# A change to a kernel

A Trainium2 kernel in Tile for eight cores. Each change is traced through the code before it is run; then its result is given, and at the end why.

## The inputs

From the reference program:

~~~python
kernel_name = 'mk_prb_d1_jaxref_r4_10e0ce'
~~~

The reference program's inputs, by name, type and shape, before any split over the cores:

~~~text
L0_attn_x: bfloat16 [2, 2048, 256]
L0_attn_W_in: bfloat16 [256, 1024]
L0_attn_conv_w: bfloat16 [512, 4]
L0_attn_conv_b: bfloat16 [512]
L0_attn_W_x: bfloat16 [512, 96]
L0_attn_W_dt: bfloat16 [64, 512]
L0_attn_b_dt: bfloat16 [512]
L0_attn_A_log: bfloat16 [512, 16]
L0_attn_D: bfloat16 [512]
L0_attn_W_out: bfloat16 [512, 256]
L0_ffn_ln1_g: bfloat16 [256]
L0_ffn_ln1_b: bfloat16 [256]
L0_ffn_ln2_g: bfloat16 [256]
L0_ffn_ln2_b: bfloat16 [256]
L0_ffn_wq: bfloat16 [256, 256]
L0_ffn_bq: bfloat16 [256]
L0_ffn_wk: bfloat16 [256, 256]
L0_ffn_bk: bfloat16 [256]
L0_ffn_wv: bfloat16 [256, 256]
L0_ffn_bv: bfloat16 [256]
L0_ffn_wo: bfloat16 [256, 256]
L0_ffn_bo: bfloat16 [256]
L0_ffn_gate_w: bfloat16 [256, 8]
L0_ffn_gate_b: bfloat16 [8]
L0_ffn_w1: bfloat16 [8, 256, 1024]
L0_ffn_b1: bfloat16 [8, 1024]
L0_ffn_w2: bfloat16 [8, 1024, 256]
L0_ffn_b2: bfloat16 [8, 256]
~~~

## The kernel

This version passes the check below.

~~~python
from contextlib import ExitStack
import concourse.bass as bass
from concourse import mybir
from concourse.kernels.custom_comms import collective
from concourse.kernels.custom_comms.operand import DstId, remote_transfer
from concourse.kernels.custom_comms.subchip_allgather import NODE, plan
from concourse.libnrt import PhysicalAddress
ACT = mybir.ActivationFunctionType
ALU = mybir.AluOpType
AX = mybir.AxisListType
BF = mybir.dt.bfloat16
F32 = mybir.dt.float32
I32 = mybir.dt.int32
I16 = mybir.dt.int16
U32 = mybir.dt.uint32
EPS = 1e-5
ALPHA2 = 3.75 * 3.75
QUADS = [[0, 1, 2, 3], [4, 5, 6, 7]]
NBLK = 12
def input_shard_spec():
    return {
        "L0_attn_x": ("core_a", None, None),
        "L0_attn_W_dt": (None, ("core_b", "hbm")),
        "L0_attn_b_dt": (("core_b", "hbm"),),
        "L0_attn_A_log": (("core_b", "hbm"), None),
        "L0_attn_D": (("core_b", "hbm"),),
    }
def kernel(tc, ins, outs):
    nc = tc.nc
    P = {k.replace("L0_attn_", "a_").replace("L0_ffn_", "f_"): v for k, v in ins.items()}
    V, S, G, T, SY = nc.vector, nc.scalar, nc.gpsimd, nc.tensor, nc.sync
    with ExitStack() as es:
        p0 = es.enter_context(tc.tile_pool(name="p0", bufs=1))
        att = es.enter_context(tc.tile_pool(name="att", bufs=1))
        ps = es.enter_context(tc.tile_pool(name="ps", bufs=1, space=bass.MemoryType.PSUM))
        mb = es.enter_context(tc.tile_pool(name="mb", bufs=1))
        st_es = ExitStack()
        st = st_es.enter_context(tc.tile_pool(name="st", bufs=1))
        def SP(nm):
            return ps.tile([128, 2, 512], F32, name=nm, tag="S", bufs=2)
        def MP(shape, dt=F32, nm="m"):
            return ps.tile(shape, dt, name=nm, tag="m", bufs=1)
        def YP(shape, dt=F32, nm="y"):
            return ps.tile(shape, dt, name=nm, tag="y", bufs=2)
        def quad_exchange(out, src_of):
            same = plan(4, 0) == plan(4, 1)
            with tc.collective(replica_groups=[list(range(8))], shared_outs=[out], sems=2) as tcc:
                passed = tcc.remote_sem_update_broadcast(tcc.sems[1]).ins
                for arm in tc.SwitchCoreId([mybir.EngineType.Pool], n=NODE if same else 4 * NODE):
                    me = plan(4, arm.node_id_4 & 1)[arm.pa.phys]
                    transfers = []
                    for d, w in enumerate(me.writes):
                        pa = PhysicalAddress.from_phys(w.dst)
                        transfers.append(remote_transfer(dst_ids=[DstId(rid=pa.rid, pnc=pa.pnc)], dma_engine_mask=w.engines,
                                                         remote_sem=tcc.sems[0].sem, src=src_of(d), dst=out[:, me.rank, :]))
                    tcc.remote_dma_fused(transfers)
                tcc.wait_inc(tcc.sems[0], 16, acquire=[out])
                tcc.wait_inc(tcc.sems[1], passed.remote_sem_inc(), acquire=[out])
        ET = mybir.EngineType
        m1 = ExitStack()
        m1.enter_context(tc.manual_schedule(engines={ET.DVE, ET.Activation, ET.PE}))
        x = P["a_x"]
        def wload(nm, src, pool, eng, n):
            t = pool.tile([128, 2, n], BF, name=nm)
            eng.dma_start(out=t[:], in_=src.rearrange("(k p) f -> p k f", p=128))
            return t
        def vecload(nm, src, n, eng, pool=p0):
            tb = pool.tile([128, n], BF, name=nm + "b")
            eng.dma_start(out=tb[:], in_=src[:].rearrange("(k p) -> p k", p=128))
            tf = pool.tile([128, n], F32, name=nm)
            return tb, tf
        wq = wload("wq", P["f_wq"][:, :], st, S, 256)
        wk = wload("wk", P["f_wk"][:, :], st, S, 256)
        c4 = SY.partition_id() % 4
        xo = p0.tile([128, 4, 256], BF, name="xo")
        SY.dma_start(out=xo[:], in_=x[0, bass.ds(c4 * 512, 512), :].rearrange("(t p) f -> p t f", p=128))
        xh = st.tile([3, 256], BF, name="xh")
        SY.dma_start(out=xh[:], in_=x[0, bass.ds((c4 * 512 + 2045) % 2048, 3), :])
        win = wload("win", P["a_W_in"][:, :], st, SY, 1024)
        cwb = st.tile([128, 2048], BF, name="cwb")
        SY.dma_start(out=cwb[:], in_=P["a_conv_w"][:, :].rearrange("c j -> (c j)").unsqueeze(0).to_broadcast([128, 2048]))
        g1b, g1 = vecload("g1", P["f_ln1_g"], 2, S)
        b1b, b1v = vecload("b1v", P["f_ln1_b"], 2, S)
        bq_pad = p0.tile([128, 4], BF, name="bq_pad")
        V.memset(bq_pad[:], 0.0)
        for j in range(4):
            S.dma_start(out=bq_pad[32 * j + 1:32 * j + 17, :], in_=P["f_bq"][:].rearrange("(g j d) -> j d g", g=4, j=4)[j])
        cvb_b, cvb = vecload("cvb", P["a_conv_b"], 4, S)
        wx = st.tile([128, 4, 96], BF, name="wx")
        S.dma_start(out=wx[:], in_=P["a_W_x"][:, :].rearrange("(k p) f -> p k f", p=128))
        wv = wload("wv", P["f_wv"][:, :], st, SY, 256)
        bv_bc = p0.tile([128, 256], BF, name="bv_bc")
        SY.dma_start(out=bv_bc[:], in_=P["f_bv"][:].unsqueeze(0).to_broadcast([128, 256]))
        wdt = st.tile([64, 128], BF, name="wdt")
        SY.dma_start(out=wdt[:], in_=P["a_W_dt"][:, :])
        Dv_b, Dv = vecload("Dv", P["a_D"], 1, SY)
        bdt_b, bdt = vecload("bdt", P["a_b_dt"], 1, SY)
        alog_b = p0.tile([128, 16], BF, name="alog_b")
        SY.dma_start(out=alog_b[:], in_=P["a_A_log"][:, :])
        bo_bc = p0.tile([128, 256], BF, name="bo_bc")
        SY.dma_start(out=bo_bc[:], in_=P["f_bo"][:].unsqueeze(0).to_broadcast([128, 256]))
        wout = p0.tile([128, 4, 256], BF, name="wout")
        wo_pad = p0.tile([128, 4, 256], BF, name="wo_pad")
        gb_bc = p0.tile([128, 8], BF, name="gb_bc")
        gwb = p0.tile([128, 2, 8], BF, name="gwb")
        b1e = p0.tile([128, 1024], BF, name="b1e")
        b2e = p0.tile([128, 256], BF, name="b2e")
        ident = p0.tile([128, 128], BF, name="ident")
        identf = p0.tile([128, 128], F32, name="identf")
        onesf = p0.tile([128, 128], F32, name="onesf")
        onesb = p0.tile([128, 128], BF, name="onesb")
        V.memset(onesb[:], 1.0)
        V.memset(onesf[:], 1.0)
        G.affine_select(out=ident[:], in_=onesb[:], compare_op=ALU.is_equal, fill=0.0, base=0, pattern=[[-1, 128]], channel_multiplier=1)
        epst = p0.tile([128, 1], F32, name="epst")
        V.memset(epst[:], EPS)
        tiny = p0.tile([128, 1], F32, name="tiny")
        V.memset(tiny[:], 1e-6)
        jk = p0.tile([128, 1], F32, name="jk")
        S.activation(jk[:], epst[:], ACT.Sqrt)
        av0 = ps.tile([128, 256], F32, name="av0")
        V.memset(av0[:], 0.0)
        wqp = st.tile([128, 2, 4, 128], BF, name="wqp")
        wkp = st.tile([128, 2, 4, 128], BF, name="wkp")
        V.memset(wqp[:], 0.0)
        V.memset(wkp[:], 0.0)
        hm = st.tile([3, 4], F32, name="hm")
        hmo = st.tile([3, 1], F32, name="hmo")
        aux1 = p0.tile([128, 1], F32, name="aux1")
        bmask = st.tile([128, 128], BF, name="bmask")
        self4 = p0.tile([128, 4], F32, name="self4")
        bsum4 = p0.tile([128, 4], BF, name="bsum4")
        xnh = st.tile([128, 256], BF, name="xnh")
        for t_ in (aux1, bmask, self4, bsum4, xnh):
            G.memset(t_[:], 0.0)
        for j in range(4):
            r = slice(32 * j, 32 * j + 32)
            G.memset(aux1[32 * j:32 * j + 1, :], 1.0)
            G.memset(bmask[r, r], ALPHA2)
            G.memset(self4[32 * j:32 * j + 1, j:j + 1], 1.0)
            G.memset(bsum4[r, j:j + 1], 1.0)
        G.memset(hm[:], 1.0)
        G.memset(hm[:, 0:1], 0.0)
        pg4 = G.partition_id() % 4
        G.tensor_copy(hmo[:], hm[:, bass.ds(pg4, 1)])
        wu = ps.tile([128, 2, 128], F32, name="wu", tag="y", bufs=2)
        for i in range(60):
            T.matmul(wu[:, i % 2, :], lhsT=ident[:], rhs=ident[:], start=True, stop=True)
        stt = st.tile([128, 21, 6], F32, name="stt")
        mv = p0.tile([128, 21, 2], F32, name="mv")
        sq2 = st.tile([128, 2, 5], F32, name="sq2")
        rr = p0.tile([128, 2, 5], F32, name="rr")
        nn = p0.tile([128, 2, 5], F32, name="nn")
        G.memset(mv[:, 20, :], 1.0)
        def ln_stats(t, src):
            V.bn_stats(out=stt[:, t, :], in_=src)
            V.bn_aggr(out=mv[:, t, :], in_=stt[:, t, :])
        eps2 = p0.tile([128, 1], F32, name="eps2")
        V.memset(eps2[:], EPS * EPS)
        def rstd(sl):
            S.activation(sq2[:, 0, :], mv[:, sl, 1], ACT.Sqrt, bias=epst[:])
            S.activation(sq2[:, 1, :], mv[:, sl, 1], ACT.Sqrt, bias=eps2[:], scale=1.0 + EPS)
            V.reciprocal(rr[:], sq2[:])
            V.scalar_tensor_tensor(nn[:], mv[:, sl, 0].unsqueeze(1).to_broadcast([128, 2, 5]), -1.0, rr[:], ALU.mult, ALU.mult)
        OWN = slice(16, 21)
        v16 = lambda t, k: t[:, k].rearrange("p g (j c) -> p (g j) c", j=4)[:, :, 1:17]
        for k in range(2):
            V.tensor_scalar(v16(wqp, k), wq[:, k, :].rearrange("p (h d) -> p h d", d=16), 0.25, None, ALU.mult)
            V.tensor_copy(v16(wkp, k), wk[:, k, :].rearrange("p (h d) -> p h d", d=16))
        for t in range(4):
            V.bn_stats(out=stt[:, 16 + t, :], in_=xo[:, t, :])
        V.bn_stats(out=stt[0:3, 20, :], in_=xh[:])
        for t in range(4):
            V.bn_aggr(out=mv[:, 16 + t, :], in_=stt[:, 16 + t, :])
        V.bn_aggr(out=mv[0:3, 20, :], in_=stt[0:3, 20, :])
        rstd(OWN)
        V.tensor_copy(g1[:], g1b[:])
        V.tensor_copy(b1v[:], b1b[:])
        wkg = st.tile([128, 2, 512], BF, name="wkg")
        for k in range(2):
            V.tensor_scalar(wkg[:, k, :], wkp[:, k].rearrange("p g c -> p (g c)"), g1[:, k:k + 1], None, ALU.mult)
        wc = [st.tile([128, 2, 512], BF, name=f"wc{j}") for j in range(4)]
        def wcmul(j, eng):
            cwj = cwb[:].rearrange("p (c j) -> p j c", j=4)[:, j, :]
            eng.tensor_tensor(wc[j][:], win[:, :, 0:512], cwj.unsqueeze(1).to_broadcast([128, 2, 512]), ALU.mult)
        qbias = p0.tile([128, 4], F32, name="qbias")
        V.tensor_scalar(qbias[:], bq_pad[:], 0.25, None, ALU.mult)
        wcmul(2, G)
        wcmul(3, G)
        mps = MP([128, 4, 128])
        for g in range(4):
            for k in range(2):
                T.matmul(mps[:, g, :], lhsT=wkg[:, k, 128 * g:128 * (g + 1)], rhs=wkg[:, k, 128 * g:128 * (g + 1)], start=(k == 0), stop=(k == 1))
        mblk = st.tile([128, 4, 128], BF, name="mblk")
        def bank_bf(tile):
            return tile[:].rearrange("p a b -> p (a b)").bitcast(BF)[:, 0:1024].rearrange("p (k n) -> p k n", k=2)
        hnTo = st.tile([128, 2, 512], BF, name="hnTo")
        xnTo = st.tile([128, 2, 515], BF, name="xnTo")
        tp = bank_bf(SP("tp"))
        hn = st.tile([128, 4, 256], BF, name="hn")
        for i in range(4):
            V.tensor_scalar(hn[:, i, :], xo[:, i, :], rr[:, 1, i:i + 1], nn[:, 1, i:i + 1], ALU.mult, ALU.add)
            for k in range(2):
                T.transpose(tp[:, k, 128 * i:128 * i + 128], hn[:, i, 128 * k:128 * k + 128], ident[:])
        S.activation(hnTo[:, 0, :], tp[:, 0, :], ACT.Identity, bias=b1v[:, 0:1], scale=g1[:, 0:1])
        V.tensor_scalar(hnTo[:, 1, :], tp[:, 1, :], g1[:, 1:2], b1v[:, 1:2], ALU.mult, ALU.add)
        V.tensor_tensor(mblk[:], mps[:], bmask[:].unsqueeze(1).to_broadcast([128, 4, 128]), ALU.mult)
        kbias = p0.tile([128, 4], F32, name="kbias")
        kbp = MP([128, 4])
        for g in range(4):
            for k in range(2):
                T.matmul(kbp[:, g:g + 1], lhsT=wkp[:, k, g, :], rhs=b1b[:, k:k + 1], start=(k == 0), stop=(k == 1))
        V.tensor_scalar(kbias[:], kbp[:], -1.0, aux1[:], ALU.mult, ALU.add)
        tpo = bank_bf(SP("tpo"))
        xn = st.tile([128, 4, 256], BF, name="xn")
        for i in range(4):
            V.tensor_scalar(xn[:, i, :], xo[:, i, :], rr[:, 0, i:i + 1], nn[:, 0, i:i + 1], ALU.mult, ALU.add)
            for k in range(2):
                T.transpose(tpo[:, k, 128 * i:128 * i + 128], xn[:, i, 128 * k:128 * k + 128], ident[:])
        V.tensor_tensor(rr[0:3, 0, 4:5], rr[0:3, 0, 4:5], hmo[:], ALU.mult)
        V.tensor_tensor(nn[0:3, 0, 4:5], nn[0:3, 0, 4:5], hmo[:], ALU.mult)
        V.tensor_scalar(xnh[0:3, :], xh[:], rr[0:3, 0, 4:5], nn[0:3, 0, 4:5], ALU.mult, ALU.add)
        kv0m = st.tile([128, 1600], BF, name="kv0m")
        k13m = st.tile([128, 1536], BF, name="k13m")
        kv0 = att.tile([128, 4, 1600], BF, name="kv0")
        k13 = att.tile([128, 4, 1536], BF, name="k13")
        vm = kv0m[:, 512:1600].rearrange("p (t h c) -> p t h c", t=4, h=16)
        G.memset(vm[:, :, :, 0:1], 1.0)
        def qk_mm(w, g, tile):
            for k in range(2):
                T.matmul(tile, lhsT=w[:, k, g, :], rhs=hnTo[:, k, :], start=(k == 0), stop=(k == 1))
        k0p = YP([128, 512], nm="kp")
        qk_mm(wkp, 0, k0p[:])
        S.activation(kv0m[:, 0:512], k0p[:], ACT.Identity, bias=kbias[:, 0:1])
        for h in range(2):
            vp = YP([128, 2, 256], nm="vp") if h == 0 else MP([128, 2, 256], nm="vp")
            for i in range(2):
                for k in range(2):
                    T.matmul(vp[:, i, :], lhsT=hnTo[:, k, 256 * h + 128 * i:256 * h + 128 * i + 128], rhs=wv[:, k, :], start=(k == 0), stop=(k == 1))
            V.tensor_tensor(vm[:, 2 * h:2 * h + 2, :, 1:17], vp[:].rearrange("p t (h d) -> p t h d", d=16), bv_bc[:].rearrange("p (h d) -> p h d", d=16).unsqueeze(1).to_broadcast([128, 2, 16, 16]), ALU.add)
        quad_exchange(kv0[:], lambda d: kv0m[:])
        def kslice(g, kt):
            if g == 0:
                return kv0[:, kt // 4, 128 * (kt % 4):128 * (kt % 4) + 128]
            return k13[:, kt // 4, 512 * (g - 1) + 128 * (kt % 4):512 * (g - 1) + 128 * (kt % 4) + 128]
        def vslice(h, kt):
            c = 512 + 272 * (kt % 4) + 17 * h
            return kv0[:, kt // 4, c:c + 17]
        cvh = st.tile([128, 4], F32, name="cvh")
        V.tensor_copy(cvb[:], cvb_b[:])
        V.tensor_scalar(cvh[:], cvb[:], 0.5, None, ALU.mult)
        wxh = st.tile([128, 4, 96], BF, name="wxh")
        V.tensor_scalar(wxh[:], wx[:], 0.5, None, ALU.mult)
        qT0 = att.tile([128, 4, 512], BF, name="qT0")
        qT = [att.tile([128, 512], BF, name=f"qTa{g}") for g in range(4)]
        tq = st.tile([128, 4, 512], BF, name="tq")
        xso = st.tile([128, 4, 512], BF, name="xso")
        reso = st.tile([128, 4, 512], BF, name="reso")
        G.tensor_copy(identf[:], ident[:])
        cp2 = {}
        def conv_own_tokens(c):
            cp2[c] = YP([128, 512], nm="cps")
            cps = cp2[c][:]
            i = 0
            for j in (2, 3, 0, 1):
                for k in range(2):
                    T.matmul(cps, lhsT=wc[j][:, k, 128 * c:128 * c + 128], rhs=xnTo[:, k, j:j + 512], start=(i == 0), stop=(i == 7))
                    i += 1
        def silu_own_tokens(c):
            cps = cp2[c][:]
            t_ = st.tile([128, 512], BF, name="sit", bufs=2)
            S.activation(t_[:], cps, ACT.Tanh, scale=0.5, bias=cvh[:, c:c + 1])
            V.tensor_scalar(t_[:], t_[:], 1.0, None, ALU.add)
            V.scalar_tensor_tensor(xso[:, c, :], cps, cvb[:, c:c + 1], t_[:], ALU.add, ALU.mult)
        def res_own_tokens(c):
            rp_ = YP([128, 512], nm="rps")
            for k in range(2):
                T.matmul(rp_[:], lhsT=win[:, k, 512 + 128 * c:640 + 128 * c], rhs=xnTo[:, k, 3:515], start=(k == 0), stop=(k == 1))
            t_ = st.tile([128, 512], BF, name="sit", bufs=2)
            S.activation(t_[:], rp_[:], ACT.Tanh, scale=0.5)
            V.tensor_scalar(t_[:], t_[:], 1.0, None, ALU.add)
            V.tensor_tensor(reso[:, c, :], rp_[:], t_[:], ALU.mult)
        def qvar(g):
            qm = YP([128, 512], nm="qm")
            T.matmul(qm[:], lhsT=mblk[:, g, :], rhs=qT0[:, g, :], start=True, stop=True)
            V.tensor_tensor(tq[:, g, :], qm[:], qT0[:, g, :], ALU.mult)
        def place_aux(sqt, g, tile_of):
            npad = st.tile([128, 4, 4, 32], BF, name="npad", tag="npad", bufs=4) if tile_of is None else tile_of
            G.memset(npad[:], 0.0)
            V.tensor_scalar(npad[:, :, :, 0], sqt[:, :, 4 * g:4 * g + 4], -1.0, None, ALU.mult)
            pp = MP([128, 512], nm="pp")
            for t in range(4):
                T.matmul(pp[:, 128 * t:128 * t + 128], lhsT=npad[:, t].rearrange("p j c -> p (j c)"), rhs=ident[:], start=True, stop=True)
            V.tensor_tensor(qT[g][:], pp[:], qT0[:, g, :], ALU.add)
        xd_d = nc.dram_tensor("xd_d", [96, 512], BF)
        xg_d = nc.dram_tensor("xg_d", [4, 96, 512], BF)
        oT = att.tile([128, 4, 512], BF, name="oT")
        rlall = p0.tile([128, 4, 16], F32, name="rlall")
        pend = []
        def unit_s(s, g, kp):
            out = []
            for pr in range(2):
                sp = SP("sps")
                for h in range(2):
                    j = 2 * pr + h
                    for i in range(2):
                        kt = 2 * kp + i
                        T.matmul(sp[:, h, 256 * i:256 * i + 256], lhsT=kslice(g, kt)[32 * j:32 * j + 32, :], rhs=qT[g][32 * j:32 * j + 32, 256 * s:256 * s + 256], start=True, stop=True)
                pe = att.tile([128, 2, 512], BF, name="pe", bufs=5)
                S.activation(pe[:], sp[:], ACT.Exp)
                out.append(pe)
            pend.append((s, g, kp, out))
        def unit_av():
            s, g, kp, pt = pend.pop(0)
            av = av0
            for i in range(2):
                for j in range(4):
                    T.matmul(av[32 * j:32 * j + 17, :], lhsT=vslice(4 * g + j, 2 * kp + i), rhs=pt[j // 2][:, j % 2, 256 * i:256 * i + 256], start=(kp == 0 and i == 0), stop=(kp == 7 and i == 1))
            if kp == 7:
                oraw = att.tile([128, 256], F32, name="oraw", bufs=2)
                V.tensor_copy(oraw[:], av[:])
                norms.append(norm_steps(s, g, oraw))
        norms = []
        def norm_steps(s, g, oraw):
            lp = MP([128, 2, 4], nm="lp")
            for t in range(2):
                T.matmul(lp[:, t, :], lhsT=oraw[:, 128 * t:128 * t + 128], rhs=self4[:], start=True, stop=True)
            rl = rlall[:, 2 * s:2 * s + 2, 4 * g:4 * g + 4]
            V.reciprocal(rl, lp[:])
            rpad = att.tile([128, 2, 4, 32], F32, name="rpad", bufs=1)
            V.tensor_copy(rpad[:], rl.unsqueeze(3).to_broadcast([128, 2, 4, 32]))
            yield
            rp = MP([128, 256], nm="rp")
            for t in range(2):
                T.matmul(rp[:, 128 * t:128 * t + 128], lhsT=rpad[:, t].rearrange("p j c -> p (j c)"), rhs=identf[:], start=True, stop=True)
            V.tensor_tensor(oT[:, g, 256 * s:256 * s + 256], oraw[:], rp[:], ALU.mult)
            yield
        g2b, g2 = vecload("g2", P["f_ln2_g"], 2, SY)
        b2b, b2v = vecload("b2v", P["f_ln2_b"], 2, SY)
        xnb = p0.tile([128, 4, 256], F32, name="xnb")
        utri = p0.tile([128, 128], BF, name="utri")
        nhalf = p0.tile([128, 2], F32, name="nhalf")
        gw2 = p0.tile([128, 2, 8], F32, name="gw2")
        gconst = p0.tile([128, 8], F32, name="gconst")
        iota8 = p0.tile([128, 8], F32, name="iota8")
        iotan = p0.tile([128, 64 * NBLK], I16, name="iotan")
        iotab = p0.tile([128, NBLK], F32, name="iotab")
        iotap = p0.tile([128, 8], F32, name="iotap")
        ohz = p0.tile([128, 2, 128], BF, name="ohz")
        def late_constants():
            yield
            for t in range(4):
                V.tensor_scalar(xnb[:, t, :], xo[:, t, :], mv[:, 16 + t, 0:1], rr[:, 0, t:t + 1], ALU.subtract, ALU.mult)
            G.tensor_tensor(xnb[:], xnb[:], bo_bc[:].unsqueeze(1).to_broadcast([128, 4, 256]), ALU.add)
            V.tensor_copy(g2[:], g2b[:])
            V.tensor_copy(b2v[:], b2b[:])
            SY.dma_start(out=wout[:], in_=P["a_W_out"][:, :].rearrange("(k p) f -> p k f", p=128))
            G.memset(wo_pad[:], 0.0)
            for j in range(4):
                SY.dma_start(out=wo_pad[32 * j + 1:32 * j + 17, :, :], in_=P["f_wo"][:, :].rearrange("(g j d) n -> j d g n", g=4, j=4)[j])
            SY.dma_start(out=gb_bc[:], in_=P["f_gate_b"][:].unsqueeze(0).to_broadcast([128, 8]))
            SY.dma_start(out=gwb[:], in_=P["f_gate_w"][:, :].rearrange("(k p) e -> p k e", p=128))
            G.memset(b1e[:], 0.0)
            G.memset(b2e[:], 0.0)
            SY.dma_start(out=b1e[0:8, :], in_=P["f_b1"][:, :])
            SY.dma_start(out=b2e[0:8, :], in_=P["f_b2"][:, :])
            G.affine_select(out=utri[:], in_=onesb[:], compare_op=ALU.is_gt, fill=0.0, base=0, pattern=[[1, 128]], channel_multiplier=-1)
            G.memset(nhalf[:], -0.5)
            gwf = st.tile([128, 2, 8], F32, name="gwf")
            b2bc = st.tile([128, 2, 128], F32, name="b2bc")
            V.tensor_copy(gwf[:], gwb[:])
            for k in range(2):
                V.tensor_scalar(gw2[:, k, :], gwf[:, k, :], g2[:, k:k + 1], None, ALU.mult)
                V.tensor_scalar(b2bc[:, k, :], onesf[:], b2v[:, k:k + 1], None, ALU.mult)
            yield
            gcp = MP([128, 8])
            for k in range(2):
                T.matmul(gcp[:], lhsT=b2bc[:, k, :], rhs=gwf[:, k, :], start=(k == 0), stop=(k == 1))
            V.tensor_tensor(gconst[:], gcp[:], gb_bc[:], ALU.add)
            G.iota(iota8[:], pattern=[[1, 8]], base=0, channel_multiplier=0, allow_small_or_imprecise_dtypes=True)
            G.iota(iotan[:], pattern=[[1, 64 * NBLK]], base=0, channel_multiplier=0, allow_small_or_imprecise_dtypes=True)
            G.iota(iotab[:], pattern=[[1, NBLK]], base=0, channel_multiplier=0, allow_small_or_imprecise_dtypes=True)
            G.iota(iotap[:], pattern=[[128, 8]], base=0, channel_multiplier=1, allow_small_or_imprecise_dtypes=True)
            G.memset(ohz[:], 0.0)
            yield
        units = [(s, g, kp) for s in range(2) for g in range(4) for kp in range(8)]
        qs = SP("qps")
        qpt = [qs[:, 0, :], qs[:, 1, :], YP([128, 512], nm="qp")[:], YP([128, 512], nm="qp")[:]]
        for g in range(4):
            qk_mm(wqp, g, qpt[g])
        for g in range(4):
            S.activation(qT0[:, g, :], qpt[g], ACT.Identity, bias=qbias[:, g:g + 1])
        tph = MP([128, 2, 128], BF, nm="tph")
        for k in range(2):
            T.transpose(tph[:, k, :], xnh[:, 128 * k:128 * k + 128], ident[:])
        V.tensor_copy(xnTo[:, :, 0:3], tph[:, :, 0:3])
        V.tensor_copy(xnTo[:, :, 3:515], tpo[:, :, :])
        ks = SP("kps")
        for g in range(1, 3):
            qk_mm(wkp, g, ks[:, g - 1, :])
        for g in range(4):
            qvar(g)
        k3p = MP([128, 512], nm="kp")
        qk_mm(wkp, 3, k3p[:])
        kpt = [ks[:, 0, :], ks[:, 1, :], k3p[:]]
        for g in range(1, 4):
            S.activation(k13m[:, 512 * g - 512:512 * g], kpt[g - 1], ACT.Identity, bias=kbias[:, g:g + 1])
        vps = MP([128, 4, 16], nm="vps")
        for t in range(4):
            for g in range(4):
                T.matmul(vps[:, t, 4 * g:4 * g + 4], lhsT=tq[:, g, 128 * t:128 * t + 128], rhs=bsum4[:], start=True, stop=True)
        sq = st.tile([128, 4, 16], F32, name="sq")
        S.activation(sq[:], vps[:], ACT.Sqrt, bias=tiny[:])
        quad_exchange(k13[:], lambda d: k13m[:])
        wcmul(0, V)
        wcmul(1, V)
        conv_own_tokens(0)
        conv_own_tokens(1)
        for g in range(4):
            place_aux(sq, g, None)
            if g == 0:
                unit_s(*units[0])
        silu_own_tokens(0)
        silu_own_tokens(1)
        unit_s(*units[1])
        unit_av()
        conv_own_tokens(2)
        conv_own_tokens(3)
        unit_s(*units[2])
        unit_av()
        silu_own_tokens(2)
        silu_own_tokens(3)
        unit_s(*units[3])
        unit_av()
        xdp = MP([96, 512])
        for c in range(4):
            T.matmul(xdp[:], lhsT=wxh[:, c, :], rhs=xso[:, c, :], start=(c == 0), stop=(c == 3))
        xd = st.tile([96, 512], BF, name="xd")
        V.tensor_copy(xd[:], xdp[:])
        SY.dma_start(out=xd_d[:, :], in_=xd[:])
        xs = p0.tile([128, 4, 512], BF, name="xs")
        sres = p0.tile([128, 4, 512], BF, name="sres")
        collective(tc, "AllGather", ALU.bypass, QUADS, [xd_d[:, :]], [xg_d[:, :, :]])
        quad_exchange(xs[:], lambda d: xso[:, d, :])
        for d_, s_ in ((Dv, Dv_b), (bdt, bdt_b)):
            V.tensor_copy(d_[:], s_[:])
        Dvh = p0.tile([128, 1], F32, name="Dvh")
        V.tensor_scalar(Dvh[:], Dv[:], 0.5, None, ALU.mult)
        An = p0.tile([128, 16], F32, name="An")
        S.activation(An[:], alog_b[:], ACT.Exp)
        V.tensor_scalar(An[:], An[:], -1.0, None, ALU.mult)
        for _ in late_constants():
            pass
        m1.close()
        dt = p0.tile([128, 2048], F32, name="dt")
        dtx = p0.tile([128, 2048], BF, name="dtx")
        def dt_front():
            dtr = st.tile([64, 4, 512], BF, name="dtr")
            SY.dma_start(out=dtr[:], in_=xg_d[:, 0:64, :].rearrange("r p t -> p r t"))
            for q in range(4):
                dps = YP([128, 512], nm="dps")
                T.matmul(dps[:], lhsT=wdt[:], rhs=dtr[:, q, :], start=True, stop=True)
                S.activation(dt[:, 512 * q:512 * q + 512], dps[:], ACT.Softplus, bias=bdt[:])
        def dtx_half(cp):
            V.scalar_tensor_tensor(dtx[:, 1024 * cp:1024 * cp + 1024], dt[:, 1024 * cp:1024 * cp + 1024], 0.5, xs[:, 2 * cp:2 * cp + 2, :].rearrange("p a t -> p (a t)"), ALU.mult, ALU.mult)
        carry = p0.tile([128, 16], F32, name="carry")
        ypt = {}
        MB = {}
        def m_a(c, n):
            sl = slice(1024 * c, 1024 * c + 1024)
            bct = mb.tile([128, 2, 1024], BF, name="bct", bufs=3)
            for b in range(2):
                SY.dma_start(out=bct[:, b].rearrange("p (r t) -> p r t", r=2), in_=xg_d[2 * c:2 * c + 2, 64 + 16 * b + n, :].unsqueeze(0).to_broadcast([128, 2, 512]))
            dA = mb.tile([128, 1024], F32, name="dA", bufs=2)
            S.activation(dA[:], dt[:, sl], ACT.Exp, scale=An[:, n:n + 1])
            dB = mb.tile([128, 1024], BF, name="dB", bufs=2)
            G.tensor_tensor(dB[:], dtx[:, sl], bct[:, 0, :], ALU.mult)
            MB[(c, n)] = (bct, dA, dB)
        def m_b(c, n):
            bct, dA, dB = MB[(c, n)]
            hh = mb.tile([128, 1024], BF, name="hh", bufs=2)
            V.tensor_tensor_scan(hh[:], dA[:], dB[:], 0.0 if c == 0 else carry[:, n:n + 1], ALU.mult, ALU.add)
            if c < 1:
                G.tensor_copy(carry[:, n:n + 1], hh[:, 1023:1024])
            hc = mb.tile([128, 1024], BF, name="hc", bufs=2)
            (G if n % 4 == 3 else V).tensor_tensor(hc[:], hh[:], bct[:, 1, :], ALU.mult)
            MB[(c, n)] = hc
        def m_c(c, n):
            if n == 0:
                ypt[c] = [YP([128, 512], nm="yps") for _ in range(2)]
            hc = MB.pop((c, n))
            for h in range(2):
                T.matmul(ypt[c][h][:], lhsT=ident[:], rhs=hc[:, 512 * h:512 * h + 512], start=(n == 0), stop=(n == 15))
            if n == 15:
                for h in range(2):
                    q = 2 * c + h
                    yt = mb.tile([128, 512], BF, name="yt", tag="yt", bufs=1)
                    V.scalar_tensor_tensor(yt[:], xs[:, q, :], Dvh[:], ypt[c][h][:], ALU.mult, ALU.add)
                    V.scalar_tensor_tensor(sres[:, q, :], yt[:], 0.5, sres[:, q, :], ALU.mult, ALU.mult)
        ACC = [xnb[:, 2 * s:2 * s + 2, :] for s in range(2)]
        D = {}
        def TP(s, shape, dt=F32, nm="tpm"):
            if s == 0:
                return MP(shape, dt, nm=nm)
            return ps.tile(shape, dt, name=nm, tag="S", bufs=2)
        def warm(s, n):
            if s == 1:
                for _ in range(n):
                    T.matmul(av0[:], lhsT=ident[:], rhs=oT[:, 0, 0:256], start=True, stop=True)
        def tail_a(s):
            x1 = mm.tile([128, 2, 256], F32, name="x1", bufs=1)
            z = mm.tile([128, 2, 256], F32, name="z", bufs=1)
            zb = mm.tile([128, 2, 256], BF, name="zb", bufs=1)
            zT = mm.tile([128, 2, 256], F32, name="zT", bufs=1)
            sto = mm.tile([128, 2, 6], F32, name="sto")
            mvo = mm.tile([128, 2, 2], F32, name="mvo")
            for t in range(2):
                op = TP(s, [128, 256], nm="op")
                for g in range(4):
                    T.matmul(op[:], lhsT=oT[:, g, 256 * s + 128 * t:256 * s + 128 * t + 128], rhs=wo_pad[:, g, :], start=(g == 0), stop=(g == 3))
                yield 1
                V.tensor_tensor(x1[:, t, :], op[:], xnb[:, 2 * s + t, :], ALU.add)
                V.bn_stats(out=sto[:, t, :], in_=x1[:, t, :])
                V.bn_aggr(out=mvo[:, t, :], in_=sto[:, t, :])
            warm(s, 16)
            r2 = mm.tile([128, 2], F32, name="r2")
            V.tensor_scalar(r2[:], mvo[:, :, 1], EPS, None, ALU.add)
            G.tensor_tensor(r2[:], r2[:], nhalf[:], ALU.pow)
            yield
            ztp = TP(s, [128, 2, 256], nm="ztp")
            for t in range(2):
                V.tensor_scalar(z[:, t, :], x1[:, t, :], mvo[:, t, 0:1], r2[:, t:t + 1], ALU.subtract, ALU.mult)
                G.tensor_copy(zb[:, t, :], z[:, t, :])
                for k in range(2):
                    T.transpose(ztp[:, k, 128 * t:128 * t + 128], z[:, t, 128 * k:128 * k + 128], identf[:])
            warm(s, 4)
            yield 1
            V.tensor_copy(zT[:], ztp[:])
            xr = ACC[s]
            G.tensor_tensor(xr, x1[:], xo[:, 2 * s:2 * s + 2, :], ALU.add)
            lgp = TP(s, [128, 2, 8], nm="lgp")
            for t in range(2):
                for k in range(2):
                    T.matmul(lgp[:, t, :], lhsT=zT[:, k, 128 * t:128 * t + 128], rhs=gw2[:, k, :], start=(k == 0), stop=(k == 1))
            warm(s, 8)
            yield 1
            lg = mm.tile([128, 2, 8], F32, name="lg")
            V.tensor_tensor(lg[:], lgp[:], gconst[:].unsqueeze(1).to_broadcast([128, 2, 8]), ALU.add)
            mx8 = mm.tile([128, 2, 8], F32, name="mx8")
            ix8 = mm.tile([128, 2, 8], U32, name="ix8")
            for t in range(2):
                V.max(out=mx8[:, t, :], in_=lg[:, t, :])
                V.max_index(out=ix8[:, t, :], in_max=mx8[:, t, :], in_values=lg[:, t, :])
            idxf = mm.tile([128, 2], F32, name="idxf")
            V.tensor_copy(idxf[:], ix8[:, :, 0])
            oh = ohz[:, :, 0:8]
            V.tensor_tensor(oh, iota8[:].unsqueeze(1).to_broadcast([128, 2, 8]), idxf[:].unsqueeze(2).to_broadcast([128, 2, 8]), ALU.is_equal)
            rkp = TP(s, [128, 3, 8], nm="rkp")
            T.matmul(rkp[:, 0, :], lhsT=utri[:], rhs=ohz[:, 0, 0:8], start=True, stop=True)
            T.matmul(rkp[:, 1, :], lhsT=utri[:], rhs=ohz[:, 1, 0:8], start=True, stop=False)
            T.matmul(rkp[:, 1, :], lhsT=onesb[:], rhs=ohz[:, 0, 0:8], start=False, stop=True)
            for u in range(2):
                T.matmul(rkp[:, 2, :], lhsT=onesb[:], rhs=ohz[:, u, 0:8], start=(u == 0), stop=(u == 1))
            warm(s, 20)
            yield 1
            rk = mm.tile([128, 3, 8], F32, name="rk")
            V.tensor_copy(rk[:], rkp[:])
            ni = mm.tile([128, 8], I32, name="ni")
            V.tensor_scalar(ni[:], rk[:, 2, :], 63.0, None, ALU.add)
            V.tensor_single_scalar(ni[:], ni[:], 6, ALU.arith_shift_right)
            nb = mm.tile([128, 8], F32, name="nb")
            V.tensor_copy(nb[:], ni[:])
            ex = mm.tile([128, 8], F32, name="ex")
            V.tensor_tensor_scan(ex[:], onesf[:, 0:8], nb[:], 0.0, ALU.mult, ALU.add)
            V.tensor_tensor(ex[:], ex[:], nb[:], ALU.subtract)
            pa = mm.tile([128, 2, 8], F32, name="pa")
            V.scalar_tensor_tensor(pa[:], ex[:].unsqueeze(1).to_broadcast([128, 2, 8]), 64.0, rk[:, 0:2, :], ALU.mult, ALU.add)
            V.tensor_tensor(pa[:], pa[:], oh, ALU.mult)
            pos = mm.tile([128, 2], F32, name="pos")
            V.tensor_reduce(pos[:], pa[:], AX.X, ALU.add)
            cmp = mm.tile([128, NBLK, 8], F32, name="cmp")
            V.tensor_tensor(cmp[:], iotab[:].unsqueeze(2).to_broadcast([128, NBLK, 8]), ex[:].unsqueeze(1).to_broadcast([128, NBLK, 8]), ALU.is_ge)
            eb = mm.tile([128, NBLK], F32, name="eb")
            V.tensor_reduce(eb[:], cmp[:], AX.X, ALU.add)
            V.tensor_scalar(eb[:], eb[:], -1.0, None, ALU.add)
            ebi = mm.tile([128, NBLK], I32, name="ebi", bufs=2)
            V.tensor_copy(ebi[:], eb[:])
            yield
            eoh = mm.tile([128, NBLK, 64], BF, name="eoh", tag="x1", bufs=1)
            V.tensor_scalar(eoh[:], eb[:].unsqueeze(2).to_broadcast([128, NBLK, 64]), iotap[:, 0:1], None, ALU.is_equal)
            pd = mm.tile([128, 2, 64 * NBLK], BF, name="pd", tag="pd", bufs=1)
            dg = mm.tile([128, 2, 128], F32, name="dg", tag="zT", bufs=1)
            for t in range(2):
                V.tensor_scalar(pd[:, t, :], iotan[:], pos[:, t:t + 1], None, ALU.is_equal)
                G.tensor_scalar(dg[:, t, :], identf[:], pos[:, t:t + 1], 1.0, ALU.mult, ALU.mult)
            XT = mm.tile([128, 2, 64 * NBLK], BF, name="XT")
            W = 32 * NBLK
            yield
            for k in range(2):
                for c in range(2):
                    xp = TP(s, [128, W], nm="xp")
                    for t in range(2):
                        T.matmul(xp[:], lhsT=zb[:, t, 128 * k:128 * k + 128], rhs=pd[:, t, W * c:W * c + W], start=(t == 0), stop=(t == 1))
                    warm(s, 4)
                    yield 1
                    if s == 1:
                        S.activation(XT[:, k, W * c:W * c + W], xp[:], ACT.Identity, scale=g2[:, k:k + 1], bias=b2v[:, k:k + 1])
                    else:
                        V.tensor_scalar(XT[:, k, W * c:W * c + W], xp[:], g2[:, k:k + 1], b2v[:, k:k + 1], ALU.mult, ALU.add)
            pbp = TP(s, [128, 256], nm="pbp")
            for t in range(2):
                T.matmul(pbp[:, 128 * t:128 * t + 128], lhsT=onesf[:], rhs=dg[:, t, :], start=True, stop=True)
            warm(s, 8)
            yield 1
            posb = mm.tile([128, 256], F32, name="posb", tag="z", bufs=1)
            V.tensor_copy(posb[:], pbp[:])
            PT = mm.tile([128, NBLK // 2, 256], BF, name="PT")
            for q in range(NBLK // 2):
                V.tensor_scalar(PT[:, q, :], posb[:], iotap[:, q:q + 1], None, ALU.is_equal)
            yield
            ohp = TP(s, [128, 256], BF, nm="ohp")
            for t in range(2):
                T.transpose(ohp[:, 128 * t:128 * t + 128], ohz[:, t, :], ident[:])
            yield 1
            ohT = mm.tile([128, 256], BF, name="ohT")
            V.tensor_copy(ohT[:], ohp[:])
            ysb = mm.tile([128, NBLK // 2, 256], BF, name="ysb", tag="pd", bufs=1)
            D[s] = (ebi, eoh, XT, PT, ohT, ysb)
            yield
        def moe(s):
            ebi, eoh, XT, PT, ohT, ysb = D[s]
            yps_, mids = {}, {}
            def up(b):
                mp = MP([128, 512], nm="mp") if s == 0 else ps.tile([128, 512], F32, name="mp", tag="S", bufs=2)
                e = nc.values_load(ebi[0:1, b:b + 1], engines=[ET.PE], min_val=0, max_val=7)
                for f in range(8):
                    dst = mp[:, 64 * f:64 * f + 64]
                    for k in range(2):
                        T.matmul(dst, lhsT=w1[:, bass.ds(e, 1), k, 128 * f:128 * f + 128].rearrange("p a f -> p (a f)"), rhs=XT[:, k, 64 * b:64 * b + 64], start=(k == 0), stop=False)
                    T.matmul(dst, lhsT=b1e[:, 128 * f:128 * f + 128], rhs=eoh[:, b, :], start=False, stop=True)
                mid = mm.tile([128, 512], BF, name="mid", bufs=2)
                mids[b] = (mid, mp, e)
            def relu(b):
                mid, mp, e = mids[b]
                if s == 0 or b % 2:
                    V.tensor_scalar(mid[:], mp[:], 0.0, None, ALU.max)
                else:
                    S.activation(mid[:], mp[:], ACT.Relu)
            def down(b):
                mid, mp, e = mids[b]
                q, h = b // 2, b % 2
                if h == 0:
                    yps_[q] = mm.tile([128, 2, 128], BF, name="yT", bufs=2)
                yT = yps_[q]
                yp = MP([128, 2, 64], nm="yp") if s == 0 else ps.tile([128, 2, 64], F32, name="ypy", tag="y", bufs=2)
                for k in range(2):
                    for f in range(8):
                        T.matmul(yp[:, k, :], lhsT=w2[:, bass.ds(e, 1), f, 128 * k:128 * k + 128].rearrange("p a f -> p (a f)"), rhs=mid[:, 64 * f:64 * f + 64], start=(f == 0), stop=(f == 7))
                return yp, yT, q, h
            def evac(yp, yT, q, h):
                V.tensor_copy(yT[:, :, 64 * h:64 * h + 64], yp[:])
            def turn(q):
                ytp = MP([128, 256], BF, nm="ytp")
                for k in range(2):
                    T.transpose(ytp[:, 128 * k:128 * k + 128], yps_[q][:, k, :], ident[:])
                return ytp
            if s == 0:
                for b in range(NBLK):
                    up(b)
                    yield 1
                    relu(b)
                    yield
                    r = down(b)
                    yield 1
                    evac(*r)
                    if b % 2:
                        yield
                        ytp = turn(b // 2)
                        yield 1
                        V.tensor_copy(ysb[:, b // 2, :], ytp[:])
            else:
                up(0)
                relu(0)
                for b in range(NBLK):
                    if b + 1 < NBLK:
                        up(b + 1)
                        relu(b + 1)
                    r = down(b)
                    if b < 4:
                        warm(s, 2)
                    evac(*r)
                    if b % 2 == 0 and b:
                        ytp = turn(b // 2 - 1)
                        V.tensor_copy(ysb[:, b // 2 - 1, :], ytp[:])
                ytp = turn(NBLK // 2 - 1)
                V.tensor_copy(ysb[:, NBLK // 2 - 1, :], ytp[:])
        def tail_b(s):
            ebi, eoh, XT, PT, ohT, ysb = D[s]
            for t in range(2):
                fp = TP(s, [128, 256], nm="fp")
                tsl = slice(128 * t, 128 * t + 128)
                T.matmul(fp[:], lhsT=ohT[:, tsl], rhs=b2e[:], start=True, stop=False)
                for q in range(NBLK // 2):
                    T.matmul(fp[:], lhsT=PT[:, q, tsl], rhs=ysb[:, q, :], start=False, stop=(q == NBLK // 2 - 1))
                yield 1
                V.tensor_tensor(ACC[s][:, t, :], fp[:], ACC[s][:, t, :], ALU.add)
            yield
        def finish(s, t):
            fp = TP(1, [128, 256], nm="fp2")
            for c in range(4):
                T.matmul(fp[:], lhsT=yo[:, c, 256 * s + 128 * t:256 * s + 128 * t + 128], rhs=wout[:, c, :], start=(c == 0), stop=(c == 3))
            oo = mm.tile([128, 256], BF, name="oo", bufs=2)
            V.tensor_tensor(oo[:], fp[:], ACC[s][:, t, :], ALU.add)
            ev = mb.tile([128, 8, 256], BF, name="ev", tag="bct" if s == 0 else "dA", bufs=3 if s == 0 else 2)
            with tc.collective(replica_groups=[list(range(8))], shared_outs=[ev[:]], sems=1) as cc:
                (recv,) = cc.sems
                cc.remote_dma_broadcast_einops(ev[:], oo[:], remote_sem=recv, repeat="R p f -> S p R f")
                cc.wait_inc(recv, 16, acquire=[ev[:]])
            SY.dma_start(out=outs[0][:, :, :].rearrange("b (c s t p) f -> s t p (b c) f", c=4, s=2, t=2)[s, t], in_=ev[:])
        def front():
            dt_front()
            yield
            dtx_half(0)
            ready.append(1)
            yield
            dtx_half(1)
            yield
            for q in range(4):
                res_own_tokens(q)
                yield
            quad_exchange(sres[:], lambda d: reso[:, d, :])
            yield
        ready = []
        mu = [(c, n) for c in range(2) for n in range(16)]
        mi = [0]
        def mstep():
            i = mi[0]
            if i < 32:
                m_a(*mu[i])
            if 1 <= i < 33:
                m_b(*mu[i - 1])
            if 2 <= i < 34:
                m_c(*mu[i - 2])
            mi[0] += 1
        fr = front()
        tail = None
        m0 = None
        def slab0():
            yield from tail_a(0)
            yield from moe(0)
            yield from tail_b(0)
        s0 = None
        held = None
        END = object()
        for u in range(4, 64):
            unit_s(*units[u])
            if fr is not None:
                for _ in range(1):
                    if next(fr, END) is END:
                        fr = None
                        st_es.close()
                        wp = es.enter_context(tc.tile_pool(name="wp", bufs=1))
                        mm = es.enter_context(tc.tile_pool(name="mm", bufs=1))
                        w1 = wp.tile([128, 8, 2, 1024], BF, name="w1")
                        w2 = wp.tile([128, 8, 8, 256], BF, name="w2")
                        wl = list(range(8))
                        break
            elif wl and u % 2:
                e = wl.pop(0)
                SY.dma_start(out=w1[:, e], in_=P["f_w1"][e].rearrange("(k p) f -> p k f", p=128))
                SY.dma_start(out=w2[:, e], in_=P["f_w2"][e].rearrange("(k p) f -> p k f", p=128))
            if ready and m0 is None:
                m0 = u
            if m0 is not None and mi[0] < 34 * (u - m0 + 1) / (66 - m0):
                mstep()
            if norms and not held:
                if next(norms[0], END) is END:
                    norms.pop(0)
            if u == 34:
                s0 = slab0()
            if s0 is not None:
                for _ in range(2 if u > 40 else 1):
                    held = next(s0, END)
                    if held is END:
                        s0, held = None, None
                        break
            if u:
                unit_av()
        unit_av()
        while held:
            held = next(s0)
        while norms:
            if next(norms[0], END) is END:
                norms.pop(0)
        if s0 is not None:
            for _ in s0:
                pass
        for _ in tail_a(1):
            if mi[0] < 34:
                mstep()
        while mi[0] < 34:
            mstep()
        yo = mb.tile([128, 4, 512], BF, name="yo", tag="bct", bufs=3)
        quad_exchange(yo[:], lambda d: sres[:, d, :])
        finish(0, 0)
        finish(0, 1)
        for _ in moe(1):
            pass
        for _ in tail_b(1):
            pass
        finish(1, 0)
        finish(1, 1)
~~~

## The check

Each version is built for the chip and then run in the instruction-level simulator with its race detector on. The run must end, and the outputs must be finite and agree with the reference within bounds. A version can fail by a data race, a semaphore race, a deadlock, NaN or inf, wrong values, a read of memory that it has not written, or a refusal by the build. The simulator fills memory that was never written with NaN and refuses most reads of bytes that still belong to an earlier tile. Tile gives a tile its slot at its first write; tiles of one tag take their slots in the order in which the code first writes them, while other ready work may be reordered; a deadlock over slots is found when the kernel is built.

## Change 1, to the kernel above

~~~diff
--- before.py
+++ after.py
@@ -251,7 +251,7 @@
         V.tensor_scalar(cvh[:], cvb[:], 0.5, None, ALU.mult)
         wxh = st.tile([128, 4, 96], BF, name="wxh")
         V.tensor_scalar(wxh[:], wx[:], 0.5, None, ALU.mult)
-        qT0 = att.tile([128, 4, 512], BF, name="qT0")
+        qT0 = st.tile([128, 4, 512], BF, name="qT0")
         qT = [att.tile([128, 512], BF, name=f"qTa{g}") for g in range(4)]
         tq = st.tile([128, 4, 512], BF, name="tq")
         xso = st.tile([128, 4, 512], BF, name="xso")
@@ -301,6 +301,7 @@
             out = []
             for pr in range(2):
                 sp = SP("sps")
+                T.matmul(sp[:, 0, :], lhsT=ident[:], rhs=qT[g][:], start=True, stop=True)
                 for h in range(2):
                     j = 2 * pr + h
                     for i in range(2):
@@ -322,6 +323,7 @@
                 norms.append(norm_steps(s, g, oraw))
         norms = []
         def norm_steps(s, g, oraw):
+            yield
             lp = MP([128, 2, 4], nm="lp")
             for t in range(2):
                 T.matmul(lp[:, t, :], lhsT=oraw[:, 128 * t:128 * t + 128], rhs=self4[:], start=True, stop=True)
@@ -482,7 +484,7 @@
             V.tensor_tensor_scan(hh[:], dA[:], dB[:], 0.0 if c == 0 else carry[:, n:n + 1], ALU.mult, ALU.add)
             if c < 1:
                 G.tensor_copy(carry[:, n:n + 1], hh[:, 1023:1024])
-            hc = mb.tile([128, 1024], BF, name="hc", bufs=2)
+            hc = mb.tile([128, 1024], BF, name="hc", bufs=3)
             (G if n % 4 == 3 else V).tensor_tensor(hc[:], hh[:], bct[:, 1, :], ALU.mult)
             MB[(c, n)] = hc
         def m_c(c, n):
@@ -739,8 +741,8 @@
                 m_a(*mu[i])
             if 1 <= i < 33:
                 m_b(*mu[i - 1])
-            if 2 <= i < 34:
-                m_c(*mu[i - 2])
+            if 3 <= i < 35:
+                m_c(*mu[i - 3])
             mi[0] += 1
         fr = front()
         tail = None
@@ -771,7 +773,7 @@
                 SY.dma_start(out=w2[:, e], in_=P["f_w2"][e].rearrange("(k p) f -> p k f", p=128))
             if ready and m0 is None:
                 m0 = u
-            if m0 is not None and mi[0] < 34 * (u - m0 + 1) / (66 - m0):
+            if m0 is not None and mi[0] < 35 * (u - m0 + 1) / (66 - m0):
                 mstep()
             if norms and not held:
                 if next(norms[0], END) is END:
@@ -796,9 +798,9 @@
             for _ in s0:
                 pass
         for _ in tail_a(1):
-            if mi[0] < 34:
+            if mi[0] < 35:
                 mstep()
-        while mi[0] < 34:
+        while mi[0] < 35:
             mstep()
         yo = mb.tile([128, 4, 512], BF, name="yo", tag="bct", bufs=3)
         quad_exchange(yo[:], lambda d: sres[:, d, :])
~~~

### Trace

1. The diff, in order.
- `qT0` moves from pool `att` to pool `st`: 4096 bytes per partition change pools.
- `unit_s` gains one matmul per `pr`: `sp[:, 0, :]` (first bank of the two-bank `S` tile), lhsT `ident`, rhs `qT[g][:]`.
- `norm_steps` gains a bare `yield` before its first line. It concerns `lp`/`rp` (tag `m`, bufs 1), `rlall`, `rpad`, `oraw` (bufs 2) and `oT`.
- `hc` goes from 2 to 3 buffers in `mb` (+2048 bytes).
- `m_c` lags three steps instead of two, and the bound 34 becomes 35 in four places.

2. Does `qT0` outlive `st`? Its accesses are the four `S.activation(qT0[:, g, :], ...)`, `qvar`, and `place_aux`'s `V.tensor_tensor(qT[g][:], pp[:], qT0[:, g, :], ALU.add)`. All are issued before `m1.close()`. `st_es.close()` comes only when `front()` ends inside the unit loop. `unit_s` reads `qT`, which stays in `att`. Nothing touches `qT0` after its pool closes.

3. Space. While `st` is open, `att` loses 4096, `st` gains 4096 and `mb` gains 2048: net +2 KiB. Once `wp` and `mm` are open, `att` is smaller by 4 KiB and `mb` larger by 2 KiB.

4. Is the added matmul legal? lhsT is [128,128] BF and rhs [128,512] BF, both in SBUF; the output is [128,512] fp32, exactly one 2 KiB bank. For unit 0, `place_aux(sq, 0, None)` writes all of `qT[0]` before `unit_s(*units[0])`. Units 1 to 7 have g=0, and later g values follow all four `place_aux` calls.

5. Does its product leak into the scores? For h=0, i=0 and i=1 write columns 0:256 and 256:512 of the same bank with `start=True`. Per the Trainium skill's PSUM page, a first-in-group matmul clears the bits and overwrites, so the dummy's data is fully replaced. Can two TensorE writes meet in the bank? That page warns of writes from different row tiles. The dummy spans all 128 rows, so it shares row group j with the K=32 matmul that follows, rather than occupying a disjoint row tile. The TensorE page says matmuls start and complete in program order. `S.activation(pe[:], sp[:], ACT.Exp)` reads after all of them. A small doubt about mixed tile sizes remains, and no fault is shown.

6. The `hc` pipeline. Unit k has `m_a` at i=k, `m_b` at k+1 and `m_c` at k+3. At i=3: `m_a(3)`, `m_b(2)`, `m_c(0)`. `hc` for k=3 is written at i=4 into the slot of k=0, whose `m_c` ran at i=3. In the middle, i=19: `m_b(18)` reuses the slot of k=15, consumed at i=18 together with the c=0 evacuation; `m_c(16)` then takes new `ypt` tiles. Last, i=34: `m_c(31)`, with `mi` ending at 35. `MB[(c, n)]` holds the tuple until `m_b` replaces it with `hc`, and `m_c` pops it two steps later. `bct` for k reuses the slot of k-3, whose last read was in `m_b` at step k-2. Three buffers match the new lag.

7. Tag `y`. `ready` is set at u=5, so m0=5. The test `mi[0] < 35 * (u - 4) / 61` passes at u=5 (0.57), u=6 (1.15), u=8 (2.30) and u=10 (3.44). The first `m_c` is therefore at u=10. `front()` issues the four `res_own_tokens` at u=7 to 10, and at u=10 it precedes `mstep`. The `rps` tiles come before `yps`, so no slot cycle appears.

8. Now the extra `yield`. Who relies on the number of `next` calls? Units 0 to 2 have had `unit_av` before the loop; inside it, iteration u pops unit u-1. kp==7 for g=0, s=0 is unit 7, popped at u=8; its generator is appended at the end of u=8. With the change, u=9 does nothing, u=10 makes `lp`, `rl`, `rpad`, u=11 writes `oT[:, 0, 0:256]`, and u=12 ends it. The next generator is appended at u=16, so nothing queues up. g=1 and g=2 finish in the same way by u=28.

9. The last group of s=0: unit 31 is (0, 3, 7), popped at u=32. Its generator is appended at the end of u=32.
- u=33: first `next`, which stops at the added `yield`; no instruction.
- u=34: `held` is None, so the second `next` issues `lp`, the reciprocal and `rpad`, and stops at the second yield. Then `if u == 34: s0 = slab0()`, and `range(1)` gives one `next(s0, END)`.

That call enters `tail_a(0)` and issues, for t=0, `T.matmul(op[:], lhsT=oT[:, g, 256 * s + 128 * t:...], rhs=wo_pad[:, g, :], ...)` for g=0..3. At g=3 it reads `oT[:, 3, 0:128]`. Has that been written? The only writer is `V.tensor_tensor(oT[:, g, 256 * s:256 * s + 256], oraw[:], rp[:], ALU.mult)`, behind the third `next`. It has not.

10. Does the write come in time through reordering? `tail_a` yields 1, so `held` = 1. At u=35 `if norms and not held` skips the norm, and t=1 reads `oT[:, 3, 128:256]`, yielding 1 again. At u=36 the norm is skipped once more and `tail_a` goes on to its bare yield, leaving `held` None. Only at u=37 does the third `next` issue the multiply into `oT[:, 3, 0:256]`. Tile derives dependencies from code order, so the late multiply is a write after these reads and is kept behind them. No schedule can put it first.

11. Before the change, u=33 made `lp` and u=34 wrote `oT` ahead of `slab0()`, with zero iterations of slack; the added yield consumes one. What do the bytes hold? `oT` is a single-buffer `att` tile; no memset covers it, and g=3, s=0 has no earlier writer. The memory is unwritten and NaN-filled. With g=3 as the closing matmul of the group, `op` becomes NaN, then `x1`, the statistics and the routing follow.

12. The s=1 side: unit 63 is popped by the `unit_av()` after the loop, and `while norms:` drains every generator before `tail_a(1)`. That half is sound. `oraw` with two buffers also holds, since each generator ends before the second next group's copy.

13. Weighing: steps 2 to 7 show no certain fault. Step 9's read of unwritten `oT[:, 3, 0:256]` is certain on every schedule. The forecast is a failure as a read of never-written memory, with NaN as its possible visible face.

Verdict before the run: it reads memory that it has not written, or goes out of bounds (chance of passing: 4 in 100).

### Result

The version read memory that it had not written, or went out of bounds.

~~~text
concourse.bass_interp.WorkerFailure: Worker process crashed during simulation: 1 (exit code 1), 2 (exit code 1), 3 (exit code 1), 4 (exit code 1), 5 (exit code 1), 6 (exit code 1), 7 (exit code 1), 8 (exit code 1)
Worker 1 raised RuntimeError: Attempt to read data for sbuf tensor oT_927 (id: 83) accessed memory that's uninitialized
(The other workers' errors are in this exception's `raised`, and on stderr.)
~~~

## Trying a fix

Steps 9 and 10 of the trace found it: `oT_927` in the message is the tile `oT`, and the likely bytes are `oT[:, 3, 0:128]`, read by `tail_a(0)` at u=34. The group's multiply must come first, so `slab0()` is to start at u=35; the added `yield` stays.

~~~diff
--- before.py
+++ after.py
@@ -779,5 +779,5 @@
                 if next(norms[0], END) is END:
                     norms.pop(0)
-            if u == 34:
+            if u == 35:
                 s0 = slab0()
             if s0 is not None:
~~~

At u=35 `held` is still None, so the third `next` writes `oT[:, 3, 0:256]` before `slab0()` starts. The new phase moves where `held` blocks the norms. Recounted, s=1 groups 0 and 1 write `oT` at u=46 and u=59; groups 2 and 3 drain after the loop, so at most two `oraw` tiles are pending. Pools are unchanged. The remaining risk is a fault that the crash hid, such as the added matmul on `sp`. Chance of passing: 88 in 100.

The patched version passed the check.

The run confirms that building and simulating with `slab0()` started at u=35 passes, every line of change 1 kept; it was not run on a chip. The patch cures the fault by putting the multiply ahead of the reads in code order. It gives up one trip of head start for `slab0()`. The start remains a fixed trip number with no trip to spare, so one more `yield` before the multiply would bring the fault back.

## Why change 1 failed

Tile takes its dependencies from code order, so a read traced before its tile's only writer has nothing to wait for, and the later write is held behind it. Before the change only the order of the trip u=34 protected the lines: the norm's `next` stands above `if u == 34`. A chip would be harmed too: by the code's order the projection would use stale SBUF bytes for that head group (not run).

The trace in hindsight. The forecast before the run was right. Step 9 decided it by running the trips u=32 to u=34 by hand, and step 10 closed off rescue by reordering with the `held` gate up to u=37. The result settles the choice in steps 11 and 13: the checker refuses the unwritten read itself, so no NaN shows first. The mixed-tile-size doubt of step 5 is settled for the simulator only: the patched version keeps that matmul and passed. Step 3 formed no space total; the run reached simulation, so the build did find room. Step 12's claim on `oraw` recounts correctly: in the failing version the s=1, g=0 multiply falls at u=52, ahead of the copy at u=56; in the patched version it falls at u=46.

To carry over. When a `yield` is added to a generator that a loop advances one `next` per trip, recount on which trip its last write is issued against any consumer started at a fixed trip number such as `if u == 34`.
